# A change to a kernel

A Trainium2 kernel in raw Bass. Each change is traced through the code before it is run; then its result is given, and at the end why.

## The inputs

From the reference program:

~~~python
kernel_name = 'mk_flamingo_gated_d2_seqx_r4_2f54d1'
~~~

The reference program's inputs, by name, type and shape:

~~~text
x: float32 [8, 256, 512]
ctx_2048: float32 [8, 256, 512]
mask_Bx1xSxS_fk0: float32 [8, 1, 256, 256]
g_xattn: float32 [2]
g_ffn: float32 [2]
L0_ffn_gate_w: float32 [64, 512]
L0_ffn_w_gate: float32 [64, 352, 512]
L0_ffn_w_up: float32 [64, 352, 512]
L0_ffn_w_down: float32 [64, 512, 352]
L0_ffn_sh_gate: float32 [704, 512]
L0_ffn_sh_up: float32 [704, 512]
L0_ffn_sh_down: float32 [512, 704]
L1_xattn_Wq: float32 [512, 512]
L1_xattn_Wk: float32 [512, 512]
L1_xattn_Wv: float32 [512, 512]
L1_xattn_Wo: float32 [512, 512]
L1_xattn_gate: float32 [1, 32, 1, 1]
L1_ffn_router_weight: float32 [8, 512]
L1_ffn_router_bias: float32 [8]
L1_ffn_gate_up_proj: float32 [8, 512, 1024]
L1_ffn_gate_up_proj_bias: float32 [8, 1024]
L1_ffn_down_proj: float32 [8, 512, 512]
L1_ffn_down_proj_bias: float32 [8, 512]
~~~

## The kernel

This version passes the check below. Parts that the changes do not touch are left out, as marked.

~~~python
import concourse.bass as bass
from concourse import mybir
from contextlib import ExitStack
F32 = mybir.dt.float32
U32 = mybir.dt.uint32
F32R = mybir.dt.float32r
ALU = mybir.AluOpType
ACT = mybir.ActivationFunctionType
AX = mybir.AxisListType
ds = bass.ds
P = 128
B, S, D = 8, 256, 512
T = B * S
TT = T // P
ST = S // P
DC = D // P
EPS = 1e-5
E0, K0, F0 = 64, 6, 352
CAP = 2 * ((T * K0 + E0 - 1) // E0)
CT = CAP // P
SLOTS = E0 * CAP
ZROWS = 4
# ... lines 23 to 27 left out
NTOK = 512
NH, HD = 32, 16
E1, I1, K1 = 8, 512, 2
JT = 3
JC = JT * P
NJ = 2 * (((T * K1 - E1) // JC + E1 + 1) // 2)
FJ = (T * K1 // JC) - 1
MJ = (T + JC - 1) // JC
LIMIT, ALPHA = 7.0, 1.702
# ... lines 37 to 40 left out
        self.eng, self.sem, self.base, self.steps, self.n = eng, sem, base, steps, 0
# ... lines 42 to 52 left out
class Phase:
    def __init__(self, nc, ctx, prefix):
        self.nc, self.ctx, self.prefix, self.held = nc, ctx, prefix, []
        ctx.callback(self.clear)
    def sb(self, name, shape, dt=F32):
        return self.ctx.enter_context(self.nc.sbuf_tensor(self.prefix + name, shape, dt))
    def ps(self, name, shape):
        return self.ctx.enter_context(self.nc.psum_tensor(self.prefix + name, shape, F32))
    def sem(self, name):
        sem = self.nc.alloc_semaphore(name=self.prefix + name)
        self.held.append(sem)
        return sem
    def sems(self, names):
        return [self.sem(n) for n in names.split()]
    def clear(self):
        if not self.held:
            return
        self.nc.clear_and_free_semaphores(self.held)
        self.nc.all_engine_barrier()
def row(x, i):
    return x[:, ds(i, 1), :].rearrange("p o d -> p (o d)")
# ... lines 74 to 86 left out
        ph = Phase(nc, ctx, "i_")
        raw = ph.sb("raw", [P, 4])
        const_in, = ph.sems("const_in")
        block = ctx.enter_context(nc.Block())
        @block.sync
        def _(sp):
            sp.dma_start(t.ident[:, :], d["ident"]).then_inc(const_in, 16)
            sp.dma_start(t.before[:, :], d["before"]).then_inc(const_in, 16)
            sp.dma_start(raw[:, :], d["gates"]).then_inc(const_in, 16)
            sp.dma_start(t.x[:, :, :], d["x"].rearrange("b (t p) d -> p (b t) d", p=P)).then_inc(const_in, 16)
            sp.wait_ge(const_in, 64)
        @block.vector
        def _(dve):
            dve.memset(t.ones[:, :], 1.0)
            dve.memset(t.minus_half[:, :], -0.5)
        @block.scalar
        def _(act):
            act.wait_ge(const_in, 64)
            act.activation(t.gates[:, :], raw[:, :], ACT.Tanh)
def zero_slots(eng, t, d, n):
    slots = d["slots"].rearrange("(n p r) d -> n p (r d)", p=P, r=ZROWS)
# ... lines 108 to 111 left out
        ph = Phase(nc, ctx, "a_")
# ... lines 113 to 125 left out
        stats_ready, rstd_ready, q_ready, score_ready, bias_ready, prob_ready = ph.sems(
            "stats_ready rstd_ready q_ready score_ready bias_ready prob_ready")
        ctx_scaled, out_ready, x_added, batch_done, dve_step, pool_step, zero_ready = ph.sems(
            "ctx_scaled out_ready x_added batch_done dve_step pool_step zero_ready")
        block = ctx.enter_context(nc.Block())
        @block.sync
        def _(sp):
            with sp.Fori(0, B // 2) as j:
                for p in range(2):
                    b = 2 * j + p
                    sp.wait_ge(batch_done, b + 1)
                    sp.dma_start(cn[p][:, :, :], d["ctx"][ds(b, 1), :, :].rearrange("o (t p) d -> p (o t) d", p=P)).then_inc(ctx_in[p], 16)
                    sp.dma_start(ct[p][:, :, :], d["ctx_t"][ds(b, 1), :, :].rearrange("o (c p) s -> p (o c) s", p=P)).then_inc(ctx_in[p], 16)
        @block.gpsimd
        def _(pool):
            pool.sem_inc(batch_done, 2)
            pool.memset(t.zero[:, :], 0.0).then_inc(zero_ready, 1)
            pool.wait_ge(stats_ready, 1)
            row_rstd(pool, Serial(pool, pool_step, 0, 2), t)
            pool.sem_inc(rstd_ready, 1)
# ... lines 146 to 176 left out
        def _(act):
            act.wait_ge(zero_ready, 1)
            with act.Fori(0, B // 2) as j:
                for p in range(2):
                    b = 2 * j + p
                    act.wait_ge(ctx_in[p], 32 * (j + 1))
                    for k in range(ZA // B):
                        zero_slots(act, t, d, ZA // B * b + k)
                    act.wait_ge(batch_done, b + 1)
                    for e in range(DC):
                        act.wait_ge(bias_ready, DC * b + e + 1)
                        act.activation(prob[p][:, e, :], score[e][:, :], ACT.Exp, bias=nb[p][:, e:e + 1], scale=scale,
                                       accum_out=ssum[p][:, e:e + 1]).then_inc(prob_ready, 1)
# ... lines 190 to 208 left out
def transposed_tile(pe, psum, src, t):
    for c in range(DC):
        mm = pe.transpose(psum[:, c * P:(c + 1) * P], src[:, c * P:(c + 1) * P], t.ident[:, :])
    return mm
# ... lines 213 to 230 left out
def route_and_share(nc, t, d):
    W = E0 + 2
    NF = len(FTS)
    NS = NTOK // P
    with ExitStack() as ctx:
        ph = Phase(nc, ctx, "r_")
        t.xn = ph.sb("xn", [P, TT, D])
# ... lines 238 to 241 left out
        xns = [ph.sb(f"xns{p}", [P, D]) for p in range(2)]
        xts = [ph.sb(f"xts{p}", [P, D]) for p in range(2)]
        logit = ph.sb("logit", [P, TT, E0])
# ... lines 245 to 253 left out
        addr_f = ph.sb("addr_f", [P, TT, 8])
        rows = xns
        to = [ph.sb(f"to{p}", [P, 8], U32) for p in range(2)]
# ... lines 257 to 261 left out
        pg = [ph.ps(f"pg{p}", [P, NTOK]) for p in range(2)]
        pu = [ph.ps(f"pu{p}", [P, NTOK]) for p in range(2)]
        po = [ph.ps(f"po{p}", [P, D]) for p in range(2)]
        count = ph.ps("count", [P, TT, E0])
        tp, lg = pg, pu
        load = count[:, 0, :]
        router_in, weights_in, stats_ready, rstd_ready, xn_ready, xn_copied, tp_ready, xts_ready, xt_ready, logit_ready, logit_out = ph.sems(
            "router_in weights_in stats_ready rstd_ready xn_ready xn_copied tp_ready xts_ready xt_ready logit_ready logit_out")
        exp_asked, exp_ready, chosen_ready, counted, placed, loads_ready, routed, dve_step, pool_step = ph.sems(
            "exp_asked exp_ready chosen_ready counted placed loads_ready routed dve_step pool_step")
        addr_ready, staged, tiles_staged, gate_done, up_done, silu_ready, h_ready, out_done, x_added = ph.sems(
            "addr_ready staged tiles_staged gate_done up_done silu_ready h_ready out_done x_added")
        scattered = [ph.sem(f"scattered{p}") for p in range(2)]
        block = ctx.enter_context(nc.Block())
        def over(x):
            return x[:, :].unsqueeze(2).to_broadcast([P, TT, E0])
        @block.sync
        def _(sp):
            sp.dma_start(gate_wt[:, :, :], d["gate_wt"].rearrange("(c p) e -> p c e", p=P)).then_inc(router_in, 16)
            sp.dma_start(slot_base[:, :], d["slot_base"]).then_inc(router_in, 16)
            sp.dma_start(wg[:, :, :], d["sh_gate"].rearrange("(c p) f -> p c f", p=P)).then_inc(weights_in, 16)
            sp.dma_start(wu[:, :, :], d["sh_up"].rearrange("(c p) f -> p c f", p=P)).then_inc(weights_in, 16)
            for k, (f, n) in enumerate(FTS):
                sp.dma_start(wd[0:n, k, :], d["sh_down"][f:f + n, :]).then_inc(weights_in, 16)
            with sp.Fori(ZA, ZN) as n:
                zero_slots(sp, t, d, n)
# ... lines 288 to 312 left out
            def copy_tile(i, p):
                act.wait_ge(tp_ready, 2 + i + 1)
                act.wait_ge(xt_ready, i + 1)
                act.wait_ge(logit_ready, i + 1)
                act.activation(xts[p][:, :], tp[p][:, :], ACT.Copy).then_inc(xts_ready, 1)
            def copy_logits(i, p):
                act.wait_ge(logit_ready, 2 + i + 1)
                act.activation(row(logit, i), lg[p][:, 0:E0], ACT.Copy).then_inc(logit_out, 1)
# ... lines 321 to 429 left out
            def turn(i, p, first=False):
                pe.wait_ge(xn_ready, i + 1)
                if not first:
                    pe.wait_ge(xts_ready, i - 1)
                transposed_tile(pe, tp[p], xns[p], t).then_inc(tp_ready, 1)
            def logits(i, p, first=False):
                pe.wait_ge(xts_ready, i + 1)
                if not first:
                    pe.wait_ge(logit_out, i - 1)
                for c in range(DC):
                    mm = pe.matmul(lg[p][:, 0:E0], xts[p][:, c * P:(c + 1) * P], gate_wt[:, c, :], start=(c == 0), stop=(c == DC - 1))
                mm.then_inc(logit_ready, 1)
# ... lines 442 to 485 left out
def experts(nc, t, d):
    with ExitStack() as ctx:
        ph = Phase(nc, ctx, "e_")
        NF = len(FT0)
# ... lines 490 to 497 left out
        tp = [ph.ps(f"tp{p}", [P, D]) for p in range(2)]
        pg = [ph.ps(f"pg{p}", [P, D]) for p in range(2)]
        pu = [ph.ps(f"pu{p}", [P, D]) for p in range(2)]
        po = [ph.ps(f"po{p}", [P, D]) for p in range(2)]
        weights_in = [ph.sem(f"weights_in{p}") for p in range(2)]
        xs_in = [ph.sem(f"xs_in{p}") for p in range(2)]
        stored = [ph.sem(f"stored{p}") for p in range(2)]
        tp_ready, xt_ready, gate_done, up_done, silu_ready, h_ready, out_done, eo_ready = ph.sems(
            "tp_ready xt_ready gate_done up_done silu_ready h_ready out_done eo_ready")
        block = ctx.enter_context(nc.Block())
# ... lines 508 to 516 left out
        def _(sp):
            with sp.Fori(0, E0 // 2) as j:
                for p in range(2):
                    e = 2 * j + p
                    sp.wait_ge(out_done, CT * (e + 1))
                    sp.dma_start(wg[p][:, :, :], d["w_gate"][ds(e, 1), :, :, :].rearrange("o p c f -> (o p) c f")).then_inc(weights_in[p], 16)
                    sp.dma_start(wu[p][:, :, :], d["w_up"][ds(e, 1), :, :, :].rearrange("o p c f -> (o p) c f")).then_inc(weights_in[p], 16)
                    for k, (f, m) in enumerate(FT0):
                        sp.dma_start(wd[p][0:m, k, :], d["w_down"][ds(e, 1), f:f + m, :].rearrange("o f d -> (o f) d")).then_inc(weights_in[p], 16)
        @block.gpsimd
        def _(pool):
            pool.sem_inc(tp_ready, 2 * CT)
            with pool.Fori(0, E0 // 2) as j:
                for p in range(2):
                    e = 2 * j + p
                    def body(n):
                        pool.wait_ge(tp_ready, CT * (e + 1))
                        pool.dma_start(xs[p][:, 0:n, :], d["slots"][ds(e * CAP, n * P), :].rearrange("(s p) d -> p s d", p=P)).then_inc(xs_in[p], 16)
                    by_load(pool, e, body)
# ... lines 536 to 597 left out
        def _(pe):
# ... lines 599 to 607 left out
            def up(j, e, p):
                def body(n):
                    pe.wait_ge(weights_in[p], 16 * (2 + NF) * (j + 1))
                    pe.wait_ge(xt_ready, 2 + CT * (e + 1))
                    for k, (f, m) in enumerate(FT0):
# ... lines 613 to 618 left out
                        for c in range(DC):
                            mm = pe.matmul(pu[q][0:m, 0:n * P], wu[p][:, c, f:f + m], xt[p][:, c, 0:n * P], start=(c == 0), stop=(c == DC - 1))
                        mm.then_inc(up_done, 1)
                by_load(pe, e, body)
            def down(e, p):
                def body(n):
                    pe.wait_ge(h_ready, 2 + NF * (e + 1))
                    for s in range(n):
                        pe.wait_ge(eo_ready, CT * e + s + 1)
                        for k, (f, m) in enumerate(FT0):
                            mm = pe.matmul(po[(CT * p + s) % 2][:, :], h[p][0:m, k, s * P:(s + 1) * P], wd[p][0:m, k, :], start=(k == 0), stop=(k == NF - 1))
                        mm.then_inc(out_done, rest(n, s))
# ... lines 631 to 644 left out
def combine(nc, t, d, prefix, choices):
    with ExitStack() as ctx:
        ph = Phase(nc, ctx, prefix)
        addr_f = ph.sb("addr_f", [P, TT, 8])
        low = ph.sb("low", [P, TT, 8])
        frm = [ph.sb(f"frm{p}", [P, 8], U32) for p in range(2)]
        y = [ph.sb(f"y{p}", [P, choices, D]) for p in range(2)]
        addr_ready, staged, tiles_staged, y_used = ph.sems("addr_ready staged tiles_staged y_used")
        gathered = [ph.sem(f"gathered{p}") for p in range(2)]
        block = ctx.enter_context(nc.Block())
        @block.gpsimd
        def _(pool):
            pool.tensor_scalar(low[:, :, :], t.addr[:, :, :], 1.0, None, ALU.max).then_inc(addr_ready, 1)
            pool.wait_ge(addr_ready, 1)
            pool.tensor_scalar(addr_f[:, :, :], low[:, :, :], -1.0, None, ALU.add).then_inc(addr_ready, 1)
            pool.wait_ge(addr_ready, 2)
            with pool.Fori(0, TT // 2) as j:
                for p in range(2):
                    i = 2 * j + p
                    pool.wait_ge(y_used, choices * (i + 1))
                    pool.tensor_copy(frm[p][:, :], row(addr_f, i)).then_inc(staged, 1)
                    pool.wait_ge(staged, i + 1)
                    pool.sem_inc(tiles_staged, 1)
                    for k in range(choices):
                        pool.indirect_dma_start(out=y[p][:, k, :], out_offset=None, in_=d["slots"],
                                                in_offset=bass.IndirectOffsetOnAxis(ap=frm[p][:, k:k + 1], axis=0),
                                                bounds_check=SLOTS - 1, oob_is_err=False).then_inc(gathered[p], 16)
        @block.vector
        def _(dve):
            dve.sem_inc(y_used, 2 * choices)
            with dve.Fori(0, TT // 2) as j:
                for p in range(2):
                    i = 2 * j + p
                    dve.wait_ge(gathered[p], 16 * choices * (j + 1))
                    for k in range(choices):
                        xs = row(t.x, i)
# ... lines 681 to 687 stand in the diff
        t.weight = ph.sb("weight", [P, TT, K0])
        t.load = ph.sb("load", [P, E0], U32)
        with ExitStack() as inner:
            ph = Phase(nc, inner, "z_")
            t.zero = ph.sb("zero", [P, ZROWS * D])
            t.zeroed, = ph.sems("zeroed")
            layer0_attention(nc, t, d)
            route_and_share(nc, t, d)
        experts(nc, t, d)
        combine(nc, t, d, "c_", K0)
def layer1_attention(nc, t, d):
    NU = ST * NH // 2
    NM = NH // 8
    NG = NH // 4
    NP = 4
    LT = 3
    NR = 3 * NM * 4 // 2
    KT = 2 * ST
    SWAP = [i ^ (HD // 2) for i in range(32)]
    with ExitStack() as ctx:
        ph = Phase(nc, ctx, "q_")
# ... lines 709 to 722 left out
        xns = masked[:, :, :, :].rearrange("p a k s -> p a (k s)")
        top = ph.sb("top", [P, 4])
        ntop = [ph.sb(f"ntop{p}", [P, 4]) for p in range(2)]
        total = [ph.sb(f"total{p}", [P, 4]) for p in range(2)]
# ... lines 727 to 743 left out
        weights_in, ctx_in, mask_in, gates_ready, stats_ready, rstd_ready, xn_ready, xtp_ready, xt_ready = ph.sems(
            "weights_in ctx_in mask_in gates_ready stats_ready rstd_ready xn_ready xtp_ready xt_ready")
        q_done, k_done, ak_done, v_done, av_done, q_turned, k_turned, q_split, k_split, ak_high, ak_split, v_ready = ph.sems(
            "q_done k_done ak_done v_done av_done q_turned k_turned q_split k_split ak_high ak_split v_ready")
        rep_in, rep_ready, stack_done, stacked_act, stacked_dve = ph.sems("rep_in rep_ready stack_done stacked_act stacked_dve")
        score_ready, mask_used, top_ready, exp_ready, norm_ready, prob_ready, tps_ready, probt0_ready, probt1_ready, value_done = ph.sems(
            "score_ready mask_used top_ready exp_ready norm_ready prob_ready tps_ready probt0_ready probt1_ready value_done")
        ot_copied, out_ready, dve_step, pool_step, norm_seen, dve_seen = ph.sems("ot_copied out_ready dve_step pool_step norm_seen dve_seen")
        block = ctx.enter_context(nc.Block())
# ... lines 753 to 779 left out
        def _(pool):
            pool.wait_ge(stats_ready, 1)
            row_rstd(pool, Serial(pool, pool_step, 0, 2), t)
            pool.sem_inc(rstd_ready, 1)
            with pool.Fori(0, B) as b:
                for u in range(NU):
                    pool.wait_ge(norm_ready, b * NU + u + 1)
                    pool.sem_inc(norm_seen, 1)
                    for k in range(4):
                        half = prob[u % NP][:, k % 2, (k // 2) * S:(k // 2 + 1) * S]
                        pool.tensor_scalar(half, half, norm[u % 2][:, k:k + 1], 1.0, ALU.mult, ALU.mult).then_inc(prob_ready, 1)
# ... lines 791 to 919 left out
        def _(pe):
# ... lines 921 to 931 left out
            with pe.Fori(0, B) as b:
# ... lines 933 to 938 left out
                def stack(kind):
                    for c in range(8 * kind, 8 * kind + 8):
                        if c >= 4:
                            pe.wait_ge((stacked_act, stacked_dve)[c % 2], NR // 2 * b + c // 2 - 1)
                        _, m, a, _ = stack_tiles(c)
# ... lines 944 to 961 left out
                for i in range(NU + LT + 1):
                    if i < NU:
                        g, s, pr, pair = unit(i)
                        if i >= 2:
                            pe.wait_ge(exp_ready, 4 * (b * NU + i - 1))
                        for k in range(2):
                            mm = pe.matmul(score[i % 2][:, k, :], qs[64 * k:64 * k + 64, pair, s * P:(s + 1) * P], ks[64 * k:64 * k + 64, pair, :], start=True, stop=True)
                        mm.then_inc(score_ready, 1)
                    v = i - LT
                    if 0 <= v < NU:
# ... lines 972 to 975 left out
                        for k in range(2):
                            mm = transposed_tile(pe, tps[:, k, :], prob[v % NP][:, k, :], t)
                        mm.then_inc(tps_ready, 1)
                    v = i - LT - 1
                    if v >= 0 and v % 4 == 3:
# ... lines 981 to 985 left out
                        for n in range(KT):
                            for c in range(4):
                                mm = pe.matmul(ot[g % 2][32 * c:32 * c + HD, 0:S], vv[:, n, 4 * g + c, :], probt[g % 2][:, c, n, :], start=(n == 0), stop=(n == KT - 1))
                        mm.then_inc(value_done, 1)
                pe.wait_ge(ot_copied, NG * (b + 1))
                for s in range(ST):
                    for g in range(NG):
                        mm = pe.matmul(tps[:, s, :], ots[:, g, s * P:(s + 1) * P], wo[:, g, :], start=(g == 0), stop=(g == NG - 1))
                    mm.then_inc(out_ready, 1)
def moe1(nc, t, d):
    with ExitStack() as ctx:
# ... lines 997 to 1002 stand in the diff
            ph = Phase(nc, inner, "u_")
# ... lines 1004 to 1010 stand in the diff
        ph = Phase(nc, ctx, "w_")
# ... lines 1012 to 1018 stand in the diff
        xns = [ph.sb(f"xns{p}", [P, D]) for p in range(2)]
        xts = [ph.sb(f"xts{p}", [P, D]) for p in range(2)]
        logit = ph.sb("logit", [P, TT, W])
# ... lines 1022 to 1028 stand in the diff
        total = ph.sb("total", [P, TT])
        started = ph.sb("started", [P, E1, MJ])
        jobs_of = ph.sb("jobs_of", [P, E1])
        jobs_up_to = ph.sb("jobs_up_to", [P, E1, E1])
        job_end = ph.sb("job_end", [P, E1])
# ... lines 1034 to 1050 stand in the diff
        @block.sync
# ... lines 1052 to 1058 stand in the diff
        @block.gpsimd
        def _(pool):
            pool.sem_inc(xn_copied, 2)
            pool.wait_ge(stats_ready, 1)
            row_rstd(pool, Serial(pool, pool_step, 0, 2), t)
            pool.sem_inc(rstd_ready, 1)
            with pool.Fori(0, TT // 2) as j:
                for p in range(2):
                    i = 2 * j + p
                    pool.wait_ge(xn_ready, i + 1)
# ... lines 1069 to 1086 stand in the diff
            dve.sem_inc(stats_ready, 1)
            dve.wait_ge(rstd_ready, 1)
            with dve.Fori(0, TT // 2) as j:
                for p in range(2):
                    i = 2 * j + p
# ... lines 1092 to 1099 stand in the diff
            for i in range(TT):
                step(dve.max(top[:, i, :], logit[:, i, :]))
            dve.tensor_tensor(expd[:, :, :], logit[:, :, 0:E1], over(top[:, :, 0]), ALU.subtract).then_inc(exp_asked, 1)
            step(dve.memset(top[:, :, K1:8], FMIN))
# ... lines 1104 to 1107 left out
            for i in range(1, TT + 1):
                ins = dve.tensor_tensor(chosen_before[:, i, :], chosen_before[:, i - 1, :], chosen[:, i - 1, :], ALU.add)
                if i == TT:
                    ins.then_inc(chosen_ready, 1)
                else:
                    step(ins)
            dve.wait_ge(exp_ready, 1)
# ... lines 1115 to 1121 stand in the diff
            step(dve.reduce_sum(jobs_of[:, :], started[:, :, :], axis=AX.X))
            step(dve.tensor_tensor(jobs_up_to[:, :, :], jobs_of[:, :].unsqueeze(1).to_broadcast([P, E1, E1]), up_to[:, :, :], ALU.mult))
            step(dve.reduce_sum(job_end[:, :], jobs_up_to[:, :, :], axis=AX.X))
            step(dve.tensor_tensor(slot_base[:, :], job_end[:, :], jobs_of[:, :], ALU.subtract))
            step(dve.tensor_scalar(slot_base[:, :], slot_base[:, :], float(JC), 1.0, ALU.mult, ALU.add))
# ... lines 1127 to 1131 left out
            step(dve.tensor_tensor(job_counts[:, :], job_end[:, E1 - 1:E1].to_broadcast([P, NJ]), job_number[:, :], ALU.is_gt))
            step(dve.reduce_sum(total[:, 0:2], job_counts[:, :].rearrange("p (j two) -> p two j", two=2), axis=AX.X))
            step(dve.tensor_copy(t.jobs[:, 1:3], total[:, 0:2]))
            step(dve.tensor_tensor(place[:, :, :], count, slot_base[:, :].unsqueeze(1).to_broadcast([P, TT, E1]), ALU.add))
            step(dve.tensor_tensor(place[:, :, :], place[:, :, :], chosen[:, :, :], ALU.mult))
# ... lines 1137 to 1143 stand in the diff
                step(dve.tensor_tensor(taken[:, :, 0:E1], place[:, :, :], slot, ALU.is_equal))
# ... lines 1145 to 1191 stand in the diff
        xs = [ph.sb(f"xs{p}", [P, JT, D]) for p in range(2)]
        xt = [ph.sb(f"xt{p}", [P, DC, JC]) for p in range(2)]
        gate = [ph.sb(f"gate{p}", [P, JC]) for p in range(2)]
        sig = [ph.sb(f"sig{p}", [P, JC]) for p in range(2)]
        up0 = [ph.sb(f"up0{p}", [P, JC]) for p in range(2)]
        up1 = [ph.sb(f"up1{p}", [P, JC]) for p in range(2)]
        h = [ph.sb(f"h{p}", [P, NF, JC]) for p in range(2)]
        eo = [ph.sb(f"eo{p}", [P, JT, D]) for p in range(2)]
        tp = [ph.ps(f"tp{p}", [P, D]) for p in range(2)]
# ... lines 1201 to 1214 stand in the diff
        def expert_of(eng, job):
            return eng.value_load(t.job_expert[0:1, ds(job, 1)], min_val=0, max_val=E1 - 1)
        def slots_of(job):
# ... lines 1218 to 1230 stand in the diff
            with sp.Fori(1, NJ // 2) as j:
                for p in range(2):
                    job = 2 * j + p
                    with sp.If(n > job):
                        e = expert_of(sp, job)
                        sp.wait_ge(tp_ready, JT * (job - 1))
                        sp.dma_start(xs[p][:, :, :], slots_of(job)).then_inc(xs_in[p], 16)
                        sp.wait_ge(out_done, JT * (job - 1))
                        load_weights(e, p)
        @block.gpsimd
# ... lines 1241 to 1263 stand in the diff
                    act.activation(xt[p][:, :, s * P:(s + 1) * P], tp[(JT * p + s) % 2][:, :].rearrange("p (c s) -> p c s", c=DC),
                                   ACT.Copy).then_inc(xt_ready, 1)
            act.sem_inc(glu_ready, 2)
            copy_rows(0, 0)
            with act.Fori(0, NJ // 2) as j:
                for p in range(2):
                    job = 2 * j + p
                    with act.If(n > job):
                        for k in range(NF):
                            u = NF * job + k
                            act.wait_ge(gate_ready, u + 1)
                            act.wait_ge(glu_ready, u + 1)
                            act.activation(sig[k % 2][:, :], gate[k % 2][:, :], ACT.Sigmoid, scale=ALPHA).then_inc(sig_ready, 1)
                    with act.If(n > job + 1):
                        copy_rows(job + 1, 1 - p)
                    with act.If(n > job):
                        act.wait_ge(eo_ready, 2 + JT * (job + 1))
                        act.dma_start(slots_of(job), eo[p][:, :, :]).then_inc(stored[p], 16)
            mine = [act.value_load(t.jobs[0:1, 1 + p:2 + p], min_val=FJ // 2, max_val=NJ // 2) for p in range(2)]
            for p in range(2):
                act.wait_ge(stored[p], 16 * mine[p])
                act.sem_inc(all_stored, 1)
# ... lines 1286 to 1300 stand in the diff
                    dve.tensor_tensor(gate[k % 2][:, :], gate[k % 2][:, :], sig[k % 2][:, :], ALU.mult).then_inc(glu_ready, 1)
# ... lines 1302 to 1312 stand in the diff
                for s in range(JT):
                    dve.wait_ge(out_done, JT * job + s + 1)
                    dve.tensor_copy(eo[p][:, s, :], po[(JT * p + s) % 2][:, :]).then_inc(eo_ready, 1)
# ... lines 1316 to 1322 left out
        def _(pe):
            pe.sem_inc(xt_ready, 2)
            n = job_count(pe)
            def transposes(j, job, p):
                pe.wait_ge(xs_in[p], 16 * (j + 1))
                for s in range(JT):
                    pe.wait_ge(xt_ready, JT * job + s + 1)
                    transposed_tile(pe, tp[(JT * p + s) % 2], xs[p][:, s, :], t).then_inc(tp_ready, 1)
            def up(j, job, p):
# ... lines 1332 to 1349 stand in the diff
                    job = 2 * j + p
                    with pe.If(n > job):
                        up(j, job, p)
                    with pe.If(n > job + 1):
# ... lines 1354 to 1369 stand in the diff
        t = Shared()
        t.x = ph.sb("x", [P, TT, D])
        t.mv = ph.sb("mv", [P, TT, 2])
# ... lines 1373 to 1375 left out
        t.gates = ph.sb("gates", [P, 4])
        t.ident = ph.sb("ident", [P, P])
        t.before = ph.sb("before", [P, P])
        t.ones = ph.sb("ones", [P, P])
# ... lines 1380 to 1392 stand in the diff
    from concourse.bass_utils import run_bass_kernel_spmd as _run
    a = {k: np.ascontiguousarray(v) for k, v in inputs.items()}
    def chunked(w):
# ... lines 1396 to 1415 left out
    arrays = {
# ... lines 1417 to 1440 left out
        "job_number": np.broadcast_to(np.arange(NJ, dtype=np.float32), (128, NJ)).copy(),
        "before": np.triu(np.ones((128, 128), np.float32), 1),
    }
# ... lines 1444 to 1449 stand in the diff
~~~

## The check

Each version is built for the chip and then run in the instruction-level simulator with its race detector on. The run must end, and the outputs must be finite and agree with the reference within bounds. A version can fail by a data race, a semaphore race, a deadlock, NaN or inf, wrong values, a read of memory that it has not written, or a refusal by the build. The simulator fills memory that was never written with NaN and refuses most reads of bytes that still belong to an earlier tile.

## Change 1, to the kernel above

~~~diff
--- before.py
+++ after.py
@@ -681,7 +681,7 @@
                         w = t.weight[:, ds(i, 1), k:k + 1].rearrange("p o k -> p (o k)")
                         dve.scalar_tensor_tensor(out=xs, in0=y[p][:, k, :], scalar=w, in1=xs, op0=ALU.mult, op1=ALU.add).then_inc(y_used, 1)
                         dve.wait_ge(y_used, 2 * choices + choices * i + k + 1)
-def layer0(nc, t, d, stop):
+def layer0(nc, t, d):
     with ExitStack() as ctx:
         ph = Phase(nc, ctx, "m_")
         t.addr = ph.sb("addr", [P, TT, 8])
@@ -997,6 +997,7 @@
         ph = Phase(nc, ctx, "v_")
         t.addr = ph.sb("addr", [P, TT, 8])
         t.weight = ph.sb("weight", [P, TT, K1])
+        t.mix = ph.sb("mix", [P, TT, E1])
         t.job_expert = ph.sb("job_expert", [P, NJ], U32)
         t.jobs = ph.sb("jobs", [P, 4], U32)
         with ExitStack() as inner:
@@ -1004,7 +1005,7 @@
             t.xn = ph.sb("xn", [P, TT, D])
             route1(nc, t, d)
             experts1(nc, t, d)
-        combine(nc, t, d, "y_", K1)
+        combine_and_store(nc, t, d)
 def route1(nc, t, d):
     W = E1 + 8 - K1
     with ExitStack() as ctx:
@@ -1012,7 +1013,6 @@
         stats6 = ph.sb("stats6", [P, TT, 6])
         router_t = ph.sb("router_t", [P, DC, E1])
         router_b = ph.sb("router_b", [P, E1])
-        down_b = ph.sb("down_b", [E1, D])
         job_starts = ph.sb("job_starts", [P, E1, MJ])
         up_to = ph.sb("up_to", [P, E1, E1])
         job_number = ph.sb("job_number", [P, NJ])
@@ -1022,7 +1022,6 @@
         taken = ph.sb("taken", [P, TT, W])
         top = ph.sb("top", [P, TT, 8])
         expd = ph.sb("expd", [P, TT, E1])
-        mix = ph.sb("mix", [P, TT, E1])
         chosen = ph.sb("chosen", [P, TT, E1])
         chosen_before = ph.sb("chosen_before", [P, TT + 1, E1])
         place = ph.sb("place", [P, TT, E1])
@@ -1034,17 +1033,15 @@
         slot_base = ph.sb("slot_base", [P, E1])
         ended = ph.sb("ended", [P, NJ, E1])
         job_counts = ph.sb("job_counts", [P, NJ])
-        mixt = ph.sb("mixt", [E1, T])
         tp = [ph.ps(f"tp{p}", [P, D]) for p in range(2)]
-        lg = ph.ps("lg", [P, D])
-        mt = ph.ps("mt", [E1, T])
-        out = ph.ps("out", [P, D])
-        count = lg[:, 0:TT * E1].rearrange("p (i e) -> p i e", e=E1)
-        load = lg[:, TT * E1:(TT + 1) * E1]
+        lg = [ph.ps(f"lg{p}", [P, D]) for p in range(2)]
+        counts = ph.ps("counts", [P, D])
+        count = counts[:, 0:TT * E1].rearrange("p (i e) -> p i e", e=E1)
+        load = counts[:, TT * E1:(TT + 1) * E1]
         weights_in, stats_ready, rstd_ready, xn_ready, xn_copied, tp_ready, xts_ready, logit_ready, logit_out = ph.sems(
             "weights_in stats_ready rstd_ready xn_ready xn_copied tp_ready xts_ready logit_ready logit_out")
-        exp_asked, exp_ready, mix_ready, mt_ready, mixt_ready, bias_ready, x_added, chosen_ready, counted, dve_step, pool_step = ph.sems(
-            "exp_asked exp_ready mix_ready mt_ready mixt_ready bias_ready x_added chosen_ready counted dve_step pool_step")
+        exp_asked, exp_ready, mix_ready, chosen_ready, counted, dve_step, pool_step = ph.sems(
+            "exp_asked exp_ready mix_ready chosen_ready counted dve_step pool_step")
         block = ctx.enter_context(nc.Block())
         def over(x, n=E1):
             return x.unsqueeze(2).to_broadcast([P, TT, n])
@@ -1052,7 +1049,6 @@
         def _(sp):
             sp.dma_start(router_t[:, :, :], d["router_t"].rearrange("(c p) e -> p c e", p=P)).then_inc(weights_in, 16)
             sp.dma_start(router_b[:, :], d["router_b"]).then_inc(weights_in, 16)
-            sp.dma_start(down_b[:, :], d["down_b"]).then_inc(weights_in, 16)
             sp.dma_start(job_starts[:, :, :], d["job_starts"]).then_inc(weights_in, 16)
             sp.dma_start(up_to[:, :, :], d["up_to"]).then_inc(weights_in, 16)
             sp.dma_start(job_number[:, :], d["job_number"]).then_inc(weights_in, 16)
@@ -1069,18 +1065,23 @@
                     pool.tensor_copy(row(t.xn, i), xns[p][:, :]).then_inc(xn_copied, 1)
         @block.scalar
         def _(act):
-            with act.Fori(0, TT // 2) as j:
-                for p in range(2):
-                    i = 2 * j + p
-                    act.wait_ge(tp_ready, 2 + i + 1)
-                    act.wait_ge(logit_ready, i + 1)
-                    act.activation(xts[p][:, :], tp[p][:, :], ACT.Copy).then_inc(xts_ready, 1)
-                    act.wait_ge(logit_ready, 2 + i + 1)
-                    act.activation(logit[:, ds(i, 1), 0:E1].rearrange("p o e -> p (o e)"), lg[:, 0:E1], ACT.Copy).then_inc(logit_out, 1)
+            def copy_tile(i, p):
+                act.wait_ge(tp_ready, 2 + i + 1)
+                act.wait_ge(logit_ready, i + 1)
+                act.activation(xts[p][:, :], tp[p][:, :], ACT.Copy).then_inc(xts_ready, 1)
+            def copy_logits(i, p):
+                act.wait_ge(logit_ready, 2 + i + 1)
+                act.activation(logit[:, ds(i, 1), 0:E1].rearrange("p o e -> p (o e)"), lg[p][:, 0:E1], ACT.Copy).then_inc(logit_out, 1)
+            copy_tile(0, 0)
+            with act.Fori(0, TT // 2 - 1) as j:
+                for p in range(2):
+                    copy_tile(2 * j + p + 1, 1 - p)
+                    copy_logits(2 * j + p, p)
+            copy_tile(TT - 1, 1)
+            copy_logits(TT - 2, 0)
+            copy_logits(TT - 1, 1)
             act.wait_ge(exp_asked, 1)
             act.activation(expd[:, :, :], expd[:, :, :], ACT.Exp).then_inc(exp_ready, 1)
-            act.wait_ge(mt_ready, 1)
-            act.activation(mixt[:, :], mt[:, :], ACT.Copy).then_inc(mixt_ready, 1)
         @block.vector
         def _(dve):
             row_stats(dve, Serial(dve, dve_step, 0, ROW_STATS), t, stats6)
@@ -1092,8 +1093,8 @@
                     dve.wait_ge(tp_ready, i + 1)
                     dve.wait_ge(xn_copied, i + 1)
                     dve.tensor_scalar(xns[p][:, :], row(t.x, i), t.mv_at(i, 0), t.rstd_at(i), ALU.subtract, ALU.mult).then_inc(xn_ready, 1)
-            dve.wait_ge(logit_out, 1 + TT)
-            dve.wait_ge(weights_in, 6 * 16)
+            dve.wait_ge(logit_out, TT)
+            dve.wait_ge(weights_in, 5 * 16)
             step = Serial(dve, dve_step, ROW_STATS, 4 + 2 * TT + TT + 3 + 16 + TT + 3 * K1)
             step(dve.tensor_tensor(logit[:, :, 0:E1], logit[:, :, 0:E1], router_b[:, :].unsqueeze(1).to_broadcast([P, TT, E1]), ALU.add))
             step(dve.memset(logit[:, :, E1:W], FMIN))
@@ -1115,7 +1116,7 @@
             step(dve.tensor_tensor(expd[:, :, :], expd[:, :, :], chosen[:, :, :], ALU.mult))
             step(dve.reduce_sum(total[:, :], expd[:, :, :], axis=AX.X))
             step(dve.reciprocal(total[:, :], total[:, :]))
-            dve.tensor_tensor(mix[:, :, :], expd[:, :, :], over(total[:, :]), ALU.mult).then_inc(mix_ready, 1)
+            dve.tensor_tensor(t.mix[:, :, :], expd[:, :, :], over(total[:, :]), ALU.mult).then_inc(mix_ready, 1)
             dve.wait_ge(counted, 1)
             step(dve.tensor_copy(slot_base[:, :], load))
             step(dve.tensor_tensor(started[:, :, :], slot_base[:, :].unsqueeze(2).to_broadcast([P, E1, MJ]), job_starts[:, :, :], ALU.is_gt))
@@ -1137,7 +1138,7 @@
             for i in range(TT):
                 step(dve.max(t.addr[:, i, :], place[:, i, :]))
             dve.wait_ge(mix_ready, 1)
-            dve.tensor_scalar(expd[:, :, :], mix[:, :, :], t.gates[:, 3:4], None, ALU.mult).then_inc(mix_ready, 1)
+            dve.tensor_scalar(expd[:, :, :], t.mix[:, :, :], t.gates[:, 3:4], None, ALU.mult).then_inc(mix_ready, 1)
             dve.wait_ge(mix_ready, 2)
             for k in range(K1):
                 slot = over(t.addr[:, :, k])
@@ -1145,47 +1146,46 @@
                 step(dve.tensor_tensor(taken[:, :, 0:E1], taken[:, :, 0:E1], expd[:, :, :], ALU.mult))
                 step(dve.reduce_sum(t.weight[:, :, k], taken[:, :, 0:E1], axis=AX.X))
             step.close()
-            for i in range(TT):
-                dve.wait_ge(bias_ready, i + 1)
-                dve.scalar_tensor_tensor(out=t.x[:, i, :], in0=out[:, :], scalar=t.gates[:, 3:4], in1=t.x[:, i, :],
-                                         op0=ALU.mult, op1=ALU.add).then_inc(x_added, 1)
         @block.tensor
         def _(pe):
             pe.sem_inc(tp_ready, 2)
             pe.sem_inc(logit_ready, 2)
-            pe.sem_inc(logit_out, 1)
-            pe.wait_ge(weights_in, 6 * 16)
-            with pe.Fori(0, TT // 2) as j:
-                for p in range(2):
-                    i = 2 * j + p
-                    pe.wait_ge(xn_ready, i + 1)
-                    transposed_tile(pe, tp[p], xns[p], t).then_inc(tp_ready, 1)
-                    pe.wait_ge(xts_ready, i + 1)
-                    pe.wait_ge(logit_out, i + 1)
-                    for c in range(DC):
-                        mm = pe.matmul(lg[:, 0:E1], xts[p][:, c * P:(c + 1) * P], router_t[:, c, :], start=(c == 0), stop=(c == DC - 1))
-                    mm.then_inc(logit_ready, 1)
-            pe.wait_ge(logit_out, 1 + TT)
+            def turn(i, p, first=False):
+                pe.wait_ge(xn_ready, i + 1)
+                if not first:
+                    pe.wait_ge(xts_ready, i - 1)
+                transposed_tile(pe, tp[p], xns[p], t).then_inc(tp_ready, 1)
+            def logits(i, p, first=False):
+                pe.wait_ge(xts_ready, i + 1)
+                if not first:
+                    pe.wait_ge(logit_out, i - 1)
+                for c in range(DC):
+                    mm = pe.matmul(lg[p][:, 0:E1], xts[p][:, c * P:(c + 1) * P], router_t[:, c, :], start=(c == 0), stop=(c == DC - 1))
+                mm.then_inc(logit_ready, 1)
+            pe.wait_ge(weights_in, 5 * 16)
+            turn(0, 0, first=True)
+            for i in range(2):
+                turn(i + 1, 1 - i, first=(i == 0))
+                logits(i, i, first=True)
+            with pe.Fori(1, TT // 2 - 1) as j:
+                for p in range(2):
+                    turn(2 * j + p + 1, 1 - p)
+                    logits(2 * j + p, p)
+            turn(TT - 1, 1)
+            logits(TT - 2, 0)
+            logits(TT - 1, 1)
             pe.wait_ge(chosen_ready, 1)
             pe.matmul(count, t.before[:, :], chosen[:, :, :], start=True, stop=False)
             pe.matmul(count, t.ones[:, :], chosen_before[:, 0:TT, :], start=False, stop=True)
             pe.matmul(load, t.ones[:, :], chosen_before[:, TT, :], start=True, stop=True).then_inc(counted, 1)
-            pe.wait_ge(mix_ready, 1)
-            for i in range(TT):
-                mm = pe.transpose(mt[:, i * P:(i + 1) * P], mix[:, i, :], t.ident[:, :])
-            mm.then_inc(mt_ready, 1)
-            pe.wait_ge(mixt_ready, 1)
-            for i in range(TT):
-                if i:
-                    pe.wait_ge(x_added, i)
-                pe.matmul(out[:, :], mixt[:, i * P:(i + 1) * P], down_b[:, :], start=True, stop=True).then_inc(bias_ready, 1)
 def experts1(nc, t, d):
     NF = I1 // P
     with ExitStack() as ctx:
         ph = Phase(nc, ctx, "x_")
         addr_f = ph.sb("addr_f", [P, TT, 8])
-        rows = [ph.sb(f"rows{p}", [P, D]) for p in range(2)]
-        to = [ph.sb(f"to{p}", [P, 8], U32) for p in range(2)]
+        to = ph.sb("to", [P, TT, 8], U32)
+        down_b = ph.sb("down_b", [E1, D])
+        mixt = ph.sb("mixt", [E1, T])
         wgu = [ph.sb(f"wgu{p}", [P, DC, 2, I1]) for p in range(2)]
         wd = [ph.sb(f"wd{p}", [P, NF, D]) for p in range(2)]
         bgu = ph.sb("bgu", [P, E1, 2 * NF])
@@ -1201,14 +1201,14 @@
         pg = [ph.ps(f"pg{p}", [P, D]) for p in range(2)]
         pu = [ph.ps(f"pu{p}", [P, D]) for p in range(2)]
         po = [ph.ps(f"po{p}", [P, D]) for p in range(2)]
+        mt = [tp[0], tp[1], pg[0], pg[1]]
         weights_in = [ph.sem(f"weights_in{p}") for p in range(2)]
-        scattered = [ph.sem(f"scattered{p}") for p in range(2)]
         xs_in = [ph.sem(f"xs_in{p}") for p in range(2)]
         stored = [ph.sem(f"stored{p}") for p in range(2)]
-        addr_ready, staged, tiles_staged, all_scattered, all_stored, bias_in, tp_ready, xt_ready, gate_done, up_done = ph.sems(
-            "addr_ready staged tiles_staged all_scattered all_stored bias_in tp_ready xt_ready gate_done up_done")
-        gate_ready, up0_ready, sig_ready, up1_ready, glu_ready, h_ready, out_done, eo_ready, up_seen = ph.sems(
-            "gate_ready up0_ready sig_ready up1_ready glu_ready h_ready out_done eo_ready up_seen")
+        addr_ready, scattered, down_b_in, mt_ready, mixt_ready, bias_ready, x_added, all_stored, bias_in, tp_ready, xt_ready, gate_done, up_done = ph.sems(
+            "addr_ready scattered down_b_in mt_ready mixt_ready bias_ready x_added all_stored bias_in tp_ready xt_ready gate_done up_done")
+        gate_ready, up0_ready, sig_ready, up1_ready, glu_ready, h_ready, out_done, eo_ready = ph.sems(
+            "gate_ready up0_ready sig_ready up1_ready glu_ready h_ready out_done eo_ready")
         block = ctx.enter_context(nc.Block())
         def job_count(eng):
             return eng.value_load(t.jobs[0:1, 0:1], min_val=FJ, max_val=NJ)
@@ -1218,13 +1218,14 @@
             return d["slots"][ds(job * JC, JC), :].rearrange("(s p) d -> p s d", p=P)
         @block.sync
         def _(sp):
+            sp.dma_start(down_b[:, :], d["down_b"]).then_inc(down_b_in, 16)
             sp.dma_start(bgu[:, :, :], d["gate_up_b"]).then_inc(bias_in, 16)
             def load_weights(e, p):
                 sp.dma_start(wgu[p][:, :, :, :], d["gate_up"][ds(e, 1), :, :, :, :].rearrange("o p c g f -> (o p) c g f")).then_inc(weights_in[p], 16)
                 sp.dma_start(wd[p][:, :, :], d["down"][ds(e, 1), :, :].rearrange("o (k p) d -> p (o k) d", p=P)).then_inc(weights_in[p], 16)
             for p in range(2):
                 load_weights(expert_of(sp, p), p)
-            sp.wait_ge(all_scattered, 1)
+            sp.wait_ge(scattered, 16 * K1 * TT)
             for p in range(2):
                 sp.dma_start(xs[p][:, :, :], slots_of(p)).then_inc(xs_in[p], 16)
             n = job_count(sp)
@@ -1241,23 +1242,19 @@
         def _(pool):
             pool.tensor_scalar(addr_f[:, :, :], t.addr[:, :, :], -1.0, None, ALU.add).then_inc(addr_ready, 1)
             pool.wait_ge(addr_ready, 1)
-            scatter_rows(pool, t, d, K1, addr_f, rows, to, staged, tiles_staged, scattered)
-            pool.sem_inc(all_scattered, 1)
-            n = job_count(pool)
-            pool.sem_inc(h_ready, 2)
-            with pool.Fori(0, NJ // 2) as j:
-                for p in range(2):
-                    job = 2 * j + p
-                    with pool.If(n > job):
-                        for k in range(NF):
-                            u = NF * job + k
-                            pool.wait_ge(up0_ready, u + 1)
-                            pool.wait_ge(h_ready, u + 1)
-                            pool.sem_inc(up_seen, 1)
-                            pool.tensor_scalar(up1[k % 2][:, :], up0[k % 2][:, :], -LIMIT, 1.0, ALU.max, ALU.add).then_inc(up1_ready, 1)
+            pool.tensor_copy(to[:, :, :], addr_f[:, :, :]).then_inc(addr_ready, 1)
+            pool.wait_ge(addr_ready, 2)
+            pool.sem_inc(addr_ready, 1)
+            for i in range(TT):
+                for k in range(K1):
+                    pool.indirect_dma_start(out=d["slots"], out_offset=bass.IndirectOffsetOnAxis(ap=to[:, i, k:k + 1], axis=0),
+                                            in_=t.xn[:, i, :], in_offset=None, bounds_check=SLOTS - 1, oob_is_err=False).then_inc(scattered, 16)
         @block.scalar
         def _(act):
             n = job_count(act)
+            for k in range(DC):
+                act.wait_ge(mt_ready, k + 1)
+                act.activation(mixt[:, k * D:(k + 1) * D], mt[k][0:E1, :], ACT.Copy).then_inc(mixt_ready, 1)
             def copy_rows(job, p):
                 for s in range(JT):
                     act.wait_ge(tp_ready, JT * job + s + 1)
@@ -1286,15 +1283,28 @@
         @block.vector
         def _(dve):
             dve.sem_inc(eo_ready, 2)
+            dve.sem_inc(up0_ready, 2)
+            n = job_count(dve)
+            with dve.Fori(0, TT // 2) as j:
+                for p in range(2):
+                    i = 2 * j + p
+                    dve.wait_ge(bias_ready, i + 1)
+                    dve.scalar_tensor_tensor(out=row(t.x, i), in0=po[p][:, :], scalar=t.gates[:, 3:4], in1=row(t.x, i),
+                                             op0=ALU.mult, op1=ALU.add).then_inc(x_added, 1)
             dve.wait_ge(bias_in, 16)
-            n = job_count(dve)
             def one_job(job, j, p):
                 e = expert_of(dve, job)
-                def clamp(k):
-                    for psum, dst, half, done, ready in ((pg, gate, 0, gate_done, gate_ready), (pu, up0, 1, up_done, up0_ready)):
-                        bias = bgu[:, ds(e, 1), half * NF + k:half * NF + k + 1].rearrange("p o k -> p (o k)")
-                        dve.wait_ge(done, NF * job + k + 1)
-                        dve.tensor_scalar(dst[k % 2][:, :], psum[k % 2][:, 0:JC], bias, LIMIT, ALU.add, ALU.min).then_inc(ready, 1)
+                def clamp_gate(k):
+                    dve.wait_ge(gate_done, NF * job + k + 1)
+                    dve.tensor_scalar(gate[k % 2][:, :], pg[k % 2][:, 0:JC], bgu[:, ds(e, 1), k:k + 1].rearrange("p o k -> p (o k)"),
+                                      LIMIT, ALU.add, ALU.min).then_inc(gate_ready, 1)
+                def clamp_up(k):
+                    u = NF * job + k
+                    dve.wait_ge(up_done, u + 1)
+                    dve.tensor_scalar(up0[k % 2][:, :], pu[k % 2][:, 0:JC], bgu[:, ds(e, 1), NF + k:NF + k + 1].rearrange("p o k -> p (o k)"),
+                                      LIMIT, ALU.add, ALU.min).then_inc(up0_ready, 1)
+                    dve.wait_ge(up0_ready, 2 + u + 1)
+                    dve.tensor_scalar(up1[k % 2][:, :], up0[k % 2][:, :], -LIMIT, 1.0, ALU.max, ALU.add).then_inc(up1_ready, 1)
                 def glu(k):
                     u = NF * job + k
                     dve.wait_ge(sig_ready, u + 1)
@@ -1302,11 +1312,12 @@
                     dve.wait_ge(glu_ready, 2 + u + 1)
                     dve.wait_ge(up1_ready, u + 1)
                     dve.tensor_tensor(h[p][:, k, :], gate[k % 2][:, :], up1[k % 2][:, :], ALU.mult).then_inc(h_ready, 1)
-                    dve.wait_ge(h_ready, 2 + u + 1)
+                    dve.wait_ge(h_ready, u + 1)
                 for k in range(NF):
-                    clamp(k)
+                    clamp_gate(k)
                     if k:
                         glu(k - 1)
+                    clamp_up(k)
                 glu(NF - 1)
                 if j is not None:
                     dve.wait_ge(stored[p], 16 * j)
@@ -1332,18 +1343,30 @@
                 pe.wait_ge(weights_in[p], 32 * (j + 1))
                 pe.wait_ge(xt_ready, 2 + JT * (job + 1))
                 for k in range(NF):
-                    pe.wait_ge(h_ready, NF * job + k + 1)
+                    pe.wait_ge(up0_ready, NF * job + k + 1)
                     for half, psum, done in ((0, pg, gate_done), (1, pu, up_done)):
                         for c in range(DC):
                             mm = pe.matmul(psum[k % 2][:, 0:JC], wgu[p][:, c, half, k * P:(k + 1) * P], xt[p][:, c, :], start=(c == 0), stop=(c == DC - 1))
                         mm.then_inc(done, 1)
             def down(job, p):
-                pe.wait_ge(h_ready, 2 + NF * (job + 1))
+                pe.wait_ge(h_ready, NF * (job + 1))
                 for s in range(JT):
                     pe.wait_ge(eo_ready, JT * job + s + 1)
                     for k in range(NF):
                         mm = pe.matmul(po[(JT * p + s) % 2][:, :], h[p][:, k, s * P:(s + 1) * P], wd[p][:, k, :], start=(k == 0), stop=(k == NF - 1))
                     mm.then_inc(out_done, 1)
+            for k in range(DC):
+                for i in range(DC * k, DC * (k + 1)):
+                    mm = pe.transpose(mt[k][0:E1, (i % DC) * P:(i % DC + 1) * P], t.mix[:, i, :], t.ident[:, :])
+                mm.then_inc(mt_ready, 1)
+            pe.wait_ge(down_b_in, 16)
+            for i in range(TT):
+                if i % DC == 0:
+                    pe.wait_ge(mixt_ready, i // DC + 1)
+                if i >= 2:
+                    pe.wait_ge(x_added, i - 1)
+                pe.matmul(po[i % 2][:, :], mixt[:, i * P:(i + 1) * P], down_b[:, :], start=True, stop=True).then_inc(bias_ready, 1)
+            pe.wait_ge(x_added, TT)
             transposes(0, 0, 0)
             with pe.Fori(0, NJ // 2) as j:
                 for p in range(2):
@@ -1354,16 +1377,45 @@
                         transposes(j + p, job + 1, 1 - p)
                     with pe.If(n > job):
                         down(job, p)
-def store_x(nc, t, d):
+def combine_and_store(nc, t, d):
     with ExitStack() as ctx:
-        ph = Phase(nc, ctx, "o_")
-        stored, = ph.sems("stored")
+        ph = Phase(nc, ctx, "y_")
+        addr_f = ph.sb("addr_f", [P, TT, 8])
+        frm = ph.sb("frm", [P, TT, 8], U32)
+        y = ph.sb("y", [P, TT, K1, D])
+        addr_ready, y_added, tile_done, stored = ph.sems("addr_ready y_added tile_done stored")
+        gathered = [ph.sem(f"gathered{p}") for p in range(2)]
         block = ctx.enter_context(nc.Block())
+        @block.gpsimd
+        def _(pool):
+            pool.tensor_scalar(addr_f[:, :, :], t.addr[:, :, :], -1.0, None, ALU.add).then_inc(addr_ready, 1)
+            pool.wait_ge(addr_ready, 1)
+            pool.tensor_copy(frm[:, :, :], addr_f[:, :, :]).then_inc(addr_ready, 1)
+            pool.wait_ge(addr_ready, 2)
+            pool.sem_inc(addr_ready, 1)
+            for i in range(TT):
+                for k in range(K1):
+                    pool.indirect_dma_start(out=y[:, i, k, :], out_offset=None, in_=d["slots"],
+                                            in_offset=bass.IndirectOffsetOnAxis(ap=frm[:, i, k:k + 1], axis=0),
+                                            bounds_check=SLOTS - 1, oob_is_err=False).then_inc(gathered[k], 16)
+        @block.vector
+        def _(dve):
+            for i in range(TT):
+                for k in range(K1):
+                    dve.wait_ge(gathered[k], 16 * (i + 1))
+                    if k:
+                        dve.wait_ge(y_added, (K1 - 1) * i + k)
+                    ins = dve.scalar_tensor_tensor(out=t.x[:, i, :], in0=y[:, i, k, :], scalar=t.weight[:, i, k:k + 1], in1=t.x[:, i, :],
+                                                   op0=ALU.mult, op1=ALU.add)
+                    ins.then_inc(tile_done if k == K1 - 1 else y_added, 1)
         @block.sync
         def _(sp):
-            sp.dma_start(d["out"].rearrange("b (t p) d -> p (b t) d", p=P), t.x[:, :, :]).then_inc(stored, 16)
-            sp.wait_ge(stored, 16)
-def build(nc, d, stop=9):
+            for i in range(TT):
+                sp.wait_ge(tile_done, i + 1)
+                b, s = i // ST, i % ST
+                sp.dma_start(d["out"][b, s * P:(s + 1) * P, :], t.x[:, i, :]).then_inc(stored, 16)
+            sp.wait_ge(stored, 16 * TT)
+def build(nc, d):
     d["slots"] = nc.dram_tensor("expert_slots", (SLOTS, D), F32, kind="Internal").ap()
     with ExitStack() as ctx:
         ph = Phase(nc, ctx, "g_")
@@ -1380,13 +1432,9 @@
         t.mv_at = lambda i, k: t.mv[:, ds(i, 1), k:k + 1].rearrange("p o d -> p (o d)")
         t.rstd_at = lambda i: t.rstd[:, ds(i, 1)]
         load_constants(nc, t, d)
-        layer0(nc, t, d, stop)
-        if stop >= 3:
-            layer1_attention(nc, t, d)
-        if stop >= 4:
-            moe1(nc, t, d)
-        store_x(nc, t, d)
-_STOP = 4
+        layer0(nc, t, d)
+        layer1_attention(nc, t, d)
+        moe1(nc, t, d)
 def kernel(**inputs):
     import numpy as np
     import concourse.bacc as _bacc
@@ -1444,6 +1492,6 @@
     nc = _bacc.Bacc("TRN2", target_bir_lowering=False, num_devices=1)
     d = {n: nc.dram_tensor("in_" + n, v.shape, mybir.dt.from_np(v.dtype), kind="ExternalInput").ap() for n, v in arrays.items()}
     d["out"] = nc.dram_tensor("out_0", a["x"].shape, F32, kind="ExternalOutput").ap()
-    build(nc, d, _STOP)
+    build(nc, d)
     r = _run(nc, [{"in_" + n: v for n, v in arrays.items()}], core_ids=[0])
     return r.results[0]["out_0"]
~~~

### Trace

1. The hunks in diff order:
- layer0, build: the `stop` argument goes.
- moe1: `t.mix` [P,16,8] is allocated in phase v_, and `combine_and_store` replaces combine plus store_x.
- route1: down_b, mix, mixt, mt and out go. lg becomes two banks, count and load move to `counts`, and the loops are skewed by one tile. weights_in drops to 5*16.
- experts1 memory and semaphores: `to` covers all tiles, and down_b, mixt and mt (aliases of tp and pg) are added. There is one `scattered`.
- experts1 engines: Pool issues 32 scatters and no longer computes up1. ACT copies mt. DVE adds the bias and computes up1. PE does the mix transposes and bias matmuls and paces on up0_ready.
- combine_and_store: 32 gathers into `y`, `gathered[k]`, y_added, tile_done, and 16 stores.

2. route1 weights: the remaining loads are router_t, router_b, job_starts, up_to and job_number, five times 16 = 80. Both waits ask for 80, which is the total.

3. route1 skew, PE. `turn(0)` and `turn(1)` need no tp release. logits(0) waits xts_ready 1. turn(2) waits xts_ready 1, so tp[0] was copied. logits(1) waits xts_ready 2. At j=3: turn(7) waits xts_ready 6 and logits(6) waits logit_out 5, so lg[0] of tile 4 was copied. The loop ends at j=6 with turn(14), logits(13). The tail runs turn(15), logits(14), logits(15). Each tile occurs once.

4. route1 ACT: copy_tile(0) needs tp_ready 3 (2 preset plus 1) and logit_ready 1 (preset). copy_tile(1) needs tp_ready 4 before copy_logits(0), and PE issues turn(1) before logits(0), so there is no cycle. copy_tile(2) needs logit_ready 3, i.e. logits(0) has read xts[0]. The last trip, j=6, does copy_tile(14) and copy_logits(13); the tail covers 15, 14 and 15. DVE waits logit_out 16 with the preset gone: exact.

5. Do count and load lose accumulation? count opens with start, adds, then load starts in the same bank after count is complete. By the Trainium skill's PSUM page start clears bits, not data, so count survives. Banks: 2+2+1 = 5. t.mix is written by DVE in route1 before that block ends and read in experts1.

6. experts1 space: new are down_b 2 KiB, mixt 8 KiB and to 512 B, less rows 4 KiB. Large buffers: x 32, xn 32, wgu 32, wd 16, xs 12, xt 12, gate/sig/up0/up1 12, h 12, eo 12 give 172 KiB; the additions leave it well under 208. PSUM stays at 8 banks since mt only aliases.

7. Bias path. PE transposes mix[:, i, :] [128,8] into mt[k][0:8, ...], four per bank, and four mt_ready. ACT copies bank k into mixt[:, 512k..], giving mixt_ready k+1. PE at i=0 waits mixt_ready 1; at i=4, 2; at i=12, 4. po[i%2] for i=2 waits x_added 1, for i=15 waits 14. DVE waits bias_ready i+1 and reads po[p]. Then `pe.wait_ge(x_added, TT)` precedes transposes(0,0,0), and all mixt copies precede that, so tp and pg are free. down_b has its own semaphore, waited at 16. All closed.

8. Scatter: addr_f, then `to`, with waits 1 and 2 on addr_ready before any DMA. t.xn was completed in route1. The only scattered wait is 16*2*16 = 512, the total of all increments, so no partial count is trusted. The destinations are the slots chosen per token and choice, as before.

9. up1 on DVE. up0_ready is preset to 2 by DVE. PE `up` u waits u+1: u=0 and 1 pass on the preset, u=2 waits 3, so clamp_up(0) has read pu[0]. Was pg[0] also read? clamp_gate(0) is earlier on DVE, whose queue is strict FIFO by the Trainium skill's PSUM page. DVE waits `up0_ready >= 2+u+1` before reading up0. up1(k) overwrites what glu(k-2) read on the same engine, after its h_ready wait. ACT's sig read of gate precedes glu through sig_ready.

10. Does that order deadlock? DVE clamps gate 0, then up 0, then gate 1, then glu(0), which needs sig 0 from gate_ready 1: available. PE for u=2 needs only up0 of 0. glu(3) ends the job; h_ready, now without its preset, reaches 4 and `down` waits 4. At job 1 u=4 needs up0_ready 5, reached by clamp_up(2). No cycle.

11. combine_and_store space: y is 16*2*512*4 B = 64 KiB, with x 32 KiB and small tiles after xn is freed. Each gather has its own destination, and frm is complete by addr_ready 2.

12. Gather semaphores. Pool loops i over 16 and k over 2, each `.then_inc(gathered[k], 16)`, with no wait between. So 16 gathers can be in flight on gathered[0]. DVE executes `dve.wait_ge(gathered[k], 16 * (i + 1))`. For i=0, k=0 the count 16 should mean that y[:,0,0,:] landed. Could increments of tile 1 meet it? The Trainium skill's DMA page says each gather's 16 increments come from engines that finish independently, and that two in-flight DMAs sharing a semaphore can fill each other's count. For example, 15 increments from tile 0 and one from tile 1 give 16 while one share of tile 0 is missing. The split by k separates only the two choices, not successive tiles.

13. Does anything close it? No Pool wait depends on DVE progress, unlike the former combine, where `y_used` limited each gathered[p] to one tile's gathers and the wait asked for their whole sum. At i=7 the wait is 128 with up to 256 possible. Only i=15 waits the total, 256. The suspicion stands for i=0 to 14.

14. Rest of the phase: k=0 increments y_added to i+1, and k=1 waits y_added i+1. tile_done reaches i+1 per tile before the store. `stored` is waited only at 256, its total. out indices b=i//2, s=i%2 cover [8,256].

15. Forecast: route1 and experts1 counts close. The exposed place is gathered[k], where waits at partial totals can be met by increments of different gathers. The likely report is a semaphore race. The residual doubt is whether the detector treats gathers of one Pool queue as completing in order.

Verdict before the run: it fails with a semaphore race (chance of passing: 36 in 100).

### Result

The version failed with a semaphore race.

~~~text
SemaphoreRace: DVE (I-8402) waits for semaphore $104 y_gathered0 >= 16, which can be met by Pool (I-8305) (incremented it to 16) and also by Pool (I-8347) (incremented it to 128): on hardware the wait may pass after either.
~~~

## Trying a fix

Steps 12 and 13 found this: the DVE wait I-8402 for `y_gathered0` >= 16 should count I-8305, tile 0, but I-8347, whose increment reaches 128 = 16 * 8, tile 7, can fill it. Each tile needs its own semaphore, waited at its total, 16 * K1.

~~~diff
--- before.py
+++ after.py
@@ -1385,5 +1385,5 @@
         y = ph.sb("y", [P, TT, K1, D])
         addr_ready, y_added, tile_done, stored = ph.sems("addr_ready y_added tile_done stored")
-        gathered = [ph.sem(f"gathered{p}") for p in range(2)]
+        gathered = [ph.sem(f"gathered{i}") for i in range(TT)]
         block = ctx.enter_context(nc.Block())
         @block.gpsimd
@@ -1398,10 +1398,10 @@
                     pool.indirect_dma_start(out=y[:, i, k, :], out_offset=None, in_=d["slots"],
                                             in_offset=bass.IndirectOffsetOnAxis(ap=frm[:, i, k:k + 1], axis=0),
-                                            bounds_check=SLOTS - 1, oob_is_err=False).then_inc(gathered[k], 16)
+                                            bounds_check=SLOTS - 1, oob_is_err=False).then_inc(gathered[i], 16)
         @block.vector
         def _(dve):
             for i in range(TT):
+                dve.wait_ge(gathered[i], 16 * K1)
                 for k in range(K1):
-                    dve.wait_ge(gathered[k], 16 * (i + 1))
                     if k:
                         dve.wait_ge(y_added, (K1 - 1) * i + k)
~~~

Each `gathered[i]` receives exactly two increments of 16, and DVE waits for 32, so no gather of another tile can meet the wait and neither share can be missing. All 32 gathers can still be issued without a wait between them. The phase now holds 20 semaphores, fewer than the 42 or more of `layer1_attention`. The waits on `scattered` and `stored` already ask for totals. The remaining risk is a later fault hidden by this one. Chance of passing: 90 in 100.

The patched version passed the check.

The run confirms that one semaphore per tile, waited at its whole sum, closes the race; the patched version was not run on a chip. It cures the fault. It gives up an overlap: the first addition of a tile now waits for both gathers. "Each tile needs its own semaphore" is too strict, since one per gather would also do. The forecast's "`stored`" holds for `combine_and_store` only: `experts1` has `dve.wait_ge(stored[p], 16 * j)`, a running count.

## Why change 1 failed

The rule comes from the Trainium skill's DMA page: the increments of a DMA come from up to 16 engines that finish independently, so DMAs in flight on one semaphore can fill each other's count. A wait for a count proves the landings that it counts when every increment that it does not count is ordered after the wait, or after the increments that it counts. Here the gathers of later tiles were ordered after neither.

Before the change, `pool.wait_ge(y_used, choices * (i + 1))` kept one tile's gathers in flight per `gathered[p]`, and DVE waited for their sum. A chip is at risk too: the page reports stale partitions on trn2 from such sharing.

The trace in hindsight. Step 12 decided it, and step 13 confirmed that no Pool wait bounds the gathers; both hold. The failing run settles the doubt left in step 15: the checker does not take the gathers of one Pool queue as completing in order. The patched version keeps the route1 and experts1 code that steps 2 to 10 covered, and it passes.

To carry over. When double-buffered DMAs are flattened so that all are issued at once, compare the count of every wait on a shared DMA semaphore with all the increments that may reach it before the wait passes. If one that the wait does not count is ordered neither after the wait nor after the counted ones, the wait does not show which transfer landed.
